# A change to a kernel

A Trainium2 kernel in Tile. Each change is traced through the code before it is run; then its result is given, and at the end why.

## The inputs

The reference program's inputs, by name, type and shape:

~~~text
x: float32 [6250, 128]
src: int32 [100000]
dst: int32 [100000]
edge_type_32: int32 [100000]
node_type_16: int32 [6250]
L0_gnn_Wk: float32 [2, 16, 128, 128]
L0_gnn_Wq: float32 [2, 16, 128, 128]
L0_gnn_Wv: float32 [2, 16, 128, 128]
L0_gnn_Wa: float32 [2, 16, 128, 128]
L0_gnn_Watt: float32 [2, 8, 32, 16, 16]
L0_gnn_Wmsg: float32 [2, 8, 32, 16, 16]
L0_gnn_pri: float32 [2, 8, 32]
L0_gnn_skip: float32 [2, 16]
L0_gnn_ln_g: float32 [2, 128]
L0_gnn_ln_b: float32 [2, 128]
L0_gnn_ff_w: float32 [128, 128]
L0_gnn_ff_b: float32 [128]
~~~

## The kernel

This version passes the check below. Parts that the changes do not touch are left out, as marked.

~~~python
from contextlib import ExitStack
import concourse.bass as bass
import concourse.tile as tile
from concourse import mybir
from concourse.bass import ds
from concourse.masks import make_identity
from concourse._compat import with_exitstack
F32 = mybir.dt.float32
BF16 = mybir.dt.bfloat16
I32 = mybir.dt.int32
AF = mybir.ActivationFunctionType
ALU = mybir.AluOpType
AX = mybir.AxisListType
PSUM = bass.MemoryType.PSUM
DRAM = bass.MemoryType.DRAM
P = 128
J = 17
BIG = 1.0e30
LN_EPS = 1e-5
SB = 4
NC = 4
BINS = P // NC
# ... lines 23 to 28 stand in the diff
def blocks_and_slots(n, lam):
    import math
    tail, p, below = [], math.exp(-lam), 0.0
    for d in range(int(20 * lam) + 60):
        tail.append(max(1.0 - below, 0.0))
        below += p
        p *= lam / (d + 1)
    low = bins_of_degrees(lam)
    def most(mean):
        return mean + 4.0 * math.sqrt(mean) + 1.0
    many = next(d for d in range(low + 1, len(tail)) if most(n * tail[d]) <= P)
    assert many - low < BINS
    deepest = max(d for d in range(len(tail)) if n * tail[d] >= 5e-4)
    of_class = [n / NC * ((1.0 if d <= low else tail[d]) - tail[many]) for d in range(many)]
    own = int((of_class[0] - 4.0 * math.sqrt(of_class[0])) // P)
    def beyond(mean, dev, room):
        u = (mean - room) / dev
        at, up = math.exp(-u * u / 2) / math.sqrt(2 * math.pi), (1 + math.erf(u / 2 ** 0.5)) / 2
        m = dev * (u * up + at)
        return m, math.sqrt(max(dev * dev * ((u * u + 1) * up + u * at) - m * m, 0.0))
    left = []
    for mean in of_class:
        m, dev = beyond(mean, math.sqrt(mean), own * P)
        some = 1.0 if m > 1e-3 else 0.0
        one = NC * m + 4.0 * math.sqrt(NC) * dev + some
        m, dev = beyond(own * P, math.sqrt(mean), mean)
        share = mean * NC / n
        two = (mean * NC + 4.0 * math.sqrt(n * share * max(1 - share, 0.0) + 1.0) - NC * own * P
               + NC * m + 4.0 * math.sqrt(NC) * dev + 1.0)
        left.append(min(one, two) if some else one)
    rest = -(-int(n - NC * own * P - n * tail[many] + 4.0 * math.sqrt(n * tail[many]) + 1.0) // P)
    def slots(counts, b):
        return max([1] + [d for d in range(1, many) if counts[d] > b * P + 0.5])
    return (many, own, [slots([most(m) for m in of_class], b) for b in range(own)], [deepest],
            [slots(left, b) for b in range(rest)])
def windows_of_types(n, pad, types, width):
    import math
    low, high = [0], [0]
    for t in range(1, types):
        share = t / types
        mean, dev = pad + n * share, math.sqrt(n * share * (1 - share))
        low.append(max(0, int((mean - 5.0 * dev) // P) * P))
        high.append(int(mean + 5.0 * dev) + 1)
    assert n / types + pad + 5.0 * math.sqrt(n / types) <= width
    return low, high
@with_exitstack
def kernel_body(
    ctx: ExitStack,
    tc: tile.TileContext,
    x: bass.AP,
    src: bass.AP,
    dst: bass.AP,
    etype: bass.AP,
    ntype: bass.AP,
    Wk: bass.AP,
    Wq: bass.AP,
    Wv: bass.AP,
    Wa: bass.AP,
    Watt: bass.AP,
    Wmsg: bass.AP,
    pri: bass.AP,
    skip: bass.AP,
    ln_g: bass.AP,
    ln_b: bass.AP,
    ff_w: bass.AP,
    ff_b: bass.AP,
    out: bass.AP,
):
    nc = tc.nc
    N, D = out.shape
    NP = x.shape[0]
    NT = NP // P
    EC = src.shape[1]
    NCH = EC // J
    L, TY, _, _ = Wk.shape
    _, H, RT, HS, _ = Watt.shape
    HP = H // 2
    TG = RT // 16
    TC = TY // NC
    LOW = bins_of_degrees(P * EC / N)
    MANY, CB, own_slots, top_slots, rest_slots = blocks_and_slots(N, P * EC / N)
    KB = own_slots * NC + top_slots + rest_slots
    NB = len(KB)
# ... lines 112 to 121 left out
    assert D == P and H * HS == D and H == 8 and HS == 16 and EC % J == 0 and NP > N and L == 2
    assert max(KB) * H + P <= 512 and max(KB) <= P and min(KB) >= CH and NR >= NP and NB <= P and TY == NC * TC
# ... lines 124 to 152 left out
    bdk = wts.tile([P, RT, 2 * HS], F32, name="bdk")
    bdv = wts.tile([P, RT, 2 * HS], F32, name="bdv")
# ... lines 155 to 162 left out
    def load_edge_weights(l):
        nc.vector.memset(bdk, 0.0)
        nc.vector.memset(bdv, 0.0)
        for h in range(H):
            s = slice(h * HS, (h + 1) * HS)
            c = slice((h % 2) * HS, (h % 2 + 1) * HS)
# ... lines 169 to 171 left out
            (nc.scalar if l else nc.sync).dma_start(prit[s, :],
                                                    pri[l, h:h + 1, :].to_broadcast([HS, RT]))
    def scale_edge_weights():
        nc.vector.tensor_scalar(prit, prit, 1.0 / float(HS) ** 0.5, None, op0=ALU.mult)
        nc.vector.tensor_tensor(bdk, bdk, prit.unsqueeze(2).to_broadcast([P, RT, 2 * HS]),
# ... lines 177 to 182 left out
    def load_later():
# ... lines 184 to 189 left out
        nc.sync.dma_start(ffb, ff_b.unsqueeze(0))
# ... lines 191 to 214 left out
    def table_block(pool, ps_pool, kT, vT, i, share, bufs, store, w=1):
        for tg in range(TG):
            tt = slice(tg * 16, (tg + 1) * 16)
            st = pool.tile([P, 16, 2 * D], F32, name="st", bufs=bufs)
            for half, (yT, bd) in enumerate(((kT, bdk), (vT, bdv))):
                for hp in range(0, HP, w):
                    pt = ps_pool.tile([P, w, SB * P], F32, name="tb").rearrange(
                        "p b (t c) -> p b t c", t=16)
                    for b in range(w):
                        s = slice((hp + b) * 2 * HS, (hp + b + 1) * 2 * HS)
                        nc.tensor.matmul(pt[:, b], yT[s, i * P:(i + 1) * P], bd[s, tt, :],
                                         start=True, stop=True)
                    c0 = half * D + hp * 2 * HS
                    to = st[:, :, c0:c0 + w * 2 * HS].rearrange("p t (b c) -> p b t c", b=w)
# ... lines 229 to 294 left out
    nc.vector.tensor_tensor(ty1, ntf.unsqueeze(1).to_broadcast([P, TY, NT]),
                            colf[:, :TY].unsqueeze(2).to_broadcast([P, TY, NT]), op=ALU.is_equal)
# ... lines 297 to 315 left out
    nc.vector.tensor_reduce(place, got_t.rearrange("p (t i) -> p i t", t=TY), axis=AX.X, op=ALU.add)
# ... lines 317 to 326 left out
    for i0 in range(0, NT, 17):
        sl = slice(i0, min(i0 + 17, NT))
        k = sl.stop - sl.start
        nc.vector.tensor_tensor(col1[:, sl, 1], placeb[:, 1, sl].unsqueeze(2).to_broadcast([P, k, NT]),
                                colb[:, :NT].unsqueeze(1).to_broadcast([P, k, NT]), op=ALU.is_equal)
        nc.vector.tensor_tensor(col1[:, sl, 0], col1[:, sl, 1],
                                colb[:, sl].unsqueeze(2).to_broadcast([P, k, NT]), op=ALU.mult)
        nc.vector.tensor_scalar(col1[:, sl, 1], col1[:, sl, 1], rowf, None, op0=ALU.mult)
        nc.vector.tensor_tensor(row1[:, sl], placeb[:, 0, sl].unsqueeze(2).to_broadcast([P, k, P]),
                                colb.unsqueeze(1).to_broadcast([P, k, P]), op=ALU.is_equal)
# ... lines 337 to 354 left out
    nc.vector.tensor_reduce(odd_t[:, 1], cnt_t.rearrange("p (t i) -> p t i", t=TY),
                            axis=AX.X, op=ALU.add)
    nc.vector.tensor_scalar(odd_t[:, 1], odd_t[:, 1], float(WIN), None, op0=ALU.is_gt)
    odd = pp.tile([P, 1], F32, name="odd")
    nc.vector.tensor_reduce(odd, odd_t.rearrange("p a t -> p (a t)"), axis=AX.X, op=ALU.max)
# ... lines 360 to 364 left out
    nc.vector.tensor_reduce(nfalls[:, 0:1], falls, axis=AX.X, op=ALU.add)
# ... lines 366 to 378 left out
    def ordered(got, deg):
# ... lines 380 to 391 left out
        got.append((deg, ptr))
        yield
    def degrees_any(got):
# ... lines 395 to 403 left out
        for c in range(NCH):
# ... lines 405 to 407 left out
            nc.vector.tensor_tensor(ol, lob[:, cols].unsqueeze(2).to_broadcast([P, J, P]),
                                    colb.unsqueeze(1).to_broadcast([P, J, P]), op=ALU.is_equal)
            nc.vector.tensor_tensor(oh, hib[:, cols].unsqueeze(2).to_broadcast([P, J, NT]),
                                    colb[:, :NT].unsqueeze(1).to_broadcast([P, J, NT]),
# ... lines 412 to 417 left out
    def degrees(got):
# ... lines 419 to 436 left out
        for c0 in range(0, NEAR, SB):
# ... lines 438 to 449 left out
            nc.vector.tensor_tensor(ol, at[:, 0, sl].unsqueeze(2).to_broadcast([P, SB, P]),
                                    colf.unsqueeze(1).to_broadcast([P, SB, P]), op=ALU.is_equal)
            oh = pp2.tile([P, SB, 2, NT], BF16, name="rhb")
            nc.vector.tensor_tensor(oh[:, :, 1], at[:, 1, sl].unsqueeze(2).to_broadcast([P, SB, NT]),
                                    colf[:, :NT].unsqueeze(1).to_broadcast([P, SB, NT]),
                                    op=ALU.is_equal)
            for h in range(2):
                nc.vector.tensor_tensor(oh[:, :, h], oh[:, :, 1],
                                        nears[:, h].unsqueeze(2).to_broadcast([P, SB, NT]),
# ... lines 459 to 474 left out
    with tc.If(unsorted > 0):
        found = []
        for _ in degrees_any(found):
            pass
# ... lines 479 to 482 left out
        with tc.For_i(0, EC, 1) as j:
# ... lines 484 to 489 left out
            nc.gpsimd.indirect_dma_start(
                out=c0, out_offset=None, in_=cnt[:],
                in_offset=bass.IndirectOffsetOnAxis(ap=pair[:, 0:1], axis=0))
# ... lines 493 to 499 left out
            nc.vector.tensor_reduce(n_same, same, axis=AX.X, op=ALU.add)
            n_prior = pp.tile([P, 1], F32, name="n_prior")
            nc.vector.tensor_reduce(n_prior, prior, axis=AX.X, op=ALU.add)
# ... lines 503 to 514 left out
            to = pp.tile([P, 1], I32, name="to")
            nc.vector.tensor_tensor(to, df, spare, op=ALU.add)
            nc.gpsimd.indirect_dma_start(
                out=cnt[:], out_offset=bass.IndirectOffsetOnAxis(ap=to[:, 0:1], axis=0),
                in_=c1, in_offset=None)
            nc.gpsimd.indirect_dma_start(
                out=order[:], out_offset=bass.IndirectOffsetOnAxis(ap=pos[:, 0:1], axis=0),
# ... lines 522 to 535 left out
    with tc.manual_schedule(engines={mybir.EngineType.Pool}):
        def rank_order():
# ... lines 538 to 557 left out
            def keys_of(i0, k):
                oc = pp2.tile([P, SB, P], BF16, name="oc")
                nc.vector.tensor_tensor(
                    oc[:, :k], keyb[:, i0:i0 + k].unsqueeze(2).to_broadcast([P, k, P]),
                    colb.unsqueeze(1).to_broadcast([P, k, P]), op=ALU.is_equal)
# ... lines 563 to 574 left out
            nc.vector.tensor_reduce(tot, hist, axis=AX.X, op=ALU.add)
# ... lines 576 to 657 left out
            room = pp.tile([P, NT], F32, name="past")
            for i0, k in superblocks(NT):
# ... lines 660 to 668 left out
                nc.vector.tensor_tensor(to[:, :k], oc[:, :k],
                                        shifts.unsqueeze(1).to_broadcast([P, k, P]), op=ALU.mult)
                nc.vector.tensor_reduce(move[:, i0:i0 + k], to[:, :k], axis=AX.X, op=ALU.add)
# ... lines 672 to 674 left out
                nc.vector.tensor_reduce(rank[:, i0:i0 + k], at[:, :k], axis=AX.X, op=ALU.add)
                yield
            nc.vector.tensor_scalar(room, clsi, 1.0, float(CB * P), op0=ALU.add, op1=ALU.mult)
            nc.vector.tensor_tensor(room, rank, room, op=ALU.is_ge)
            nc.vector.tensor_tensor(move, move, room, op=ALU.mult)
# ... lines 680 to 696 left out
            for i0, k in superblocks(NT):
                sl = slice(i0, i0 + k)
                ol = pp2.tile([P, SB, P], F32, name="rl", bufs=1)
                nc.vector.tensor_tensor(
                    ol[:, :k], partf[:, 0, sl].unsqueeze(2).to_broadcast([P, k, P]),
                    colf.unsqueeze(1).to_broadcast([P, k, P]), op=ALU.is_equal)
                oh = pp2.tile([P, SB, NB], F32, name="rh", bufs=1)
                nc.vector.tensor_tensor(
                    oh[:, :k], partf[:, 1, sl].unsqueeze(2).to_broadcast([P, k, NB]),
                    colf[:, :NB].unsqueeze(1).to_broadcast([P, k, NB]), op=ALU.is_equal)
                ov = pp2.tile([P, SB, 4, NB], F32, name="rv", bufs=1)
                nc.vector.tensor_tensor(
                    ov[:, :k], oh[:, :k].unsqueeze(2).to_broadcast([P, k, 4, NB]),
                    say[:, sl].unsqueeze(3).to_broadcast([P, k, 4, NB]), op=ALU.mult)
# ... lines 711 to 737 left out
            yield "gathers"
            stored = []
            for i0, k in superblocks(NB):
                for b in range(i0, i0 + k):
                    nc.gpsimd.indirect_dma_start(
                        out=ell[:, KO[b]:KO[b] + KB[b]], out_offset=None, in_=kvs[:],
                        in_offset=bass.IndirectOffsetOnAxis(ap=start[:, b:b + 1], axis=0))
                    nc.vector.tensor_scalar(neg[:, KO[b]:KO[b] + KB[b]], colf[:, :KB[b]],
                                            degr[:, b:b + 1], -BIG, op0=ALU.is_ge, op1=ALU.mult)
                    if (b - i0) % 2 or b == i0 + k - 1:
                        yield "gathers"
                if stored:
                    nc.gpsimd.dma_start(*stored.pop())
                xr = tp.tile([P, SB, D], F32, name="xr")
                for i in range(k):
                    nc.gpsimd.indirect_dma_start(
                        out=xr[:, i, :], out_offset=None, in_=x,
                        in_offset=bass.IndirectOffsetOnAxis(ap=some[:, i0 + i:i0 + i + 1], axis=0))
                    if i % 2 or i == k - 1:
                        yield "gathers"
                stored.append((rows(xrd, i0, k), xr[:, :k]))
            nc.gpsimd.dma_start(*stored.pop())
            yield "done"
            onehot = pp.tile([P, NB, TY], F32, name="onehot")
            nc.vector.tensor_tensor(onehot, meta[:, 3].unsqueeze(2).to_broadcast([P, NB, TY]),
                                    colf[:, :TY].unsqueeze(1).to_broadcast([P, NB, TY]),
                                    op=ALU.is_equal)
            for l in range(L):
# ... lines 766 to 769 left out
                nc.vector.tensor_tensor(oa, onehot, sk.unsqueeze(1).to_broadcast([P, NB, TY]),
                                        op=ALU.mult)
                nc.vector.tensor_reduce(alpha[:, l], oa, axis=AX.X, op=ALU.add)
# ... lines 773 to 776 left out
            room = pp.tile([P, NB], F32, name="room")
            for b in range(NB):
                nc.vector.memset(room[:, b:b + 1], float(KB[b]))
# ... lines 780 to 782 left out
            nc.vector.tensor_tensor(room, degr, room, op=ALU.is_gt)
            nc.vector.tensor_reduce(two[:, 0:1], room, axis=AX.X, op=ALU.max)
            nc.vector.tensor_tensor(two[:, 0:1], two[:, 0:1], full, op=ALU.max)
            nc.vector.tensor_reduce(two[:, 1:2], degr, axis=AX.X, op=ALU.max)
# ... lines 787 to 790 left out
            nc.vector.tensor_reduce(most, two_ps, axis=AX.X, op=ALU.max)
# ... lines 792 to 805 left out
        def fetch(end):
            while fetched[0] < min(end, NT):
                g = fetched[0]
                nc.gpsimd.indirect_dma_start(
                    out=ring[:, g % TY, :], out_offset=None, in_=x,
                    in_offset=bass.IndirectOffsetOnAxis(ap=inv[:, g:g + 1], axis=0))
                fetched[0] += 1
        def linears0(got, t):
            b0, b1, _ = spans(t)
            old = spans(t - 1)[1] if t else b0
            n = b1 - old
            fetch(b1)
            at = nc.values_load(shift_t[0:1, t:t + 1], engines=engines, min_val=0,
                                max_val=HI[t] - LO[t],
                                skip_runtime_bounds_check_because="held between 0 and the most")
            yield
            hT, kT, vT = (tp.tile([P, w], F32, name=name)
                          for name, w in (("hT", WB * P), ("kT", WC), ("vT", WC)))
            if t + 1 < TY and HI[t + 1] - LO[t] > WIN:
                for yT in (kT, vT):
                    nc.gpsimd.memset(yT[:, WIN:HI[t + 1] - LO[t]], 0.0)
            if t:
                was = spans(t - 1)[0] * P
                for to, of, end in ((hT, held[0], old * P), (kT, held[1], HI[t]),
                                    (vT, held[2], HI[t])):
                    nc.vector.tensor_copy(to[:, :end - LO[t]], of[:, LO[t] - was:end - was])
            yield
            for i0 in range(0, n, SB):
                k = min(SB, n - i0)
                tr = tlin.tile([P, SB * P], F32, name="l0")
                for i in range(k):
                    nc.tensor.transpose(tr[:, i * P:(i + 1) * P],
                                        ring[:, (old + i0 + i) % TY, :], ident)
                c0 = (old - b0 + i0) * P
                nc.scalar.copy(hT[:, c0:c0 + k * P], tr[:, :k * P])
                yield
            if b1 == NT and (b1 - b0) * P < HI[t] - LO[t] + WIN:
                nc.vector.memset(hT[:, (b1 - b0) * P:], 0.0)
            for i, yT in enumerate((kT, vT)):
                ps = tlin.tile([P, SB * P], F32, name=f"l{i}")
                nc.tensor.matmul(ps, wkqv[:, i, t, :], hT[:, ds(at, WIN)], start=True, stop=True)
                yield
                if i:
                    nc.vector.tensor_copy(yT[:, ds(at, WIN)], ps)
                else:
                    nc.scalar.copy(yT[:, ds(at, WIN)], ps)
                yield
            held.clear()
            held.update(enumerate((hT, kT, vT)))
            got.append((kT, vT))
        load_later()
        tables0 = []
        def put0(st, tg, b):
            put = nc.gpsimd.indirect_dma_start(
                out=tabs[0].rearrange("(n t) c -> n (t c)", t=16),
                out_offset=bass.IndirectOffsetOnAxis(ap=rows1[:, tg, b:b + 1], axis=0),
                in_=st.rearrange("p t c -> p (t c)"), in_offset=None,
                bounds_check=NP * TG - 1, oob_is_err=False)
            for other in tables0:
                tc.declare_no_dep(put.ins, other.ins, reason="rows of other nodes")
            tables0.append(put)
        got, stage = [], ""
        for _ in linears0(got, 0):
            pass
        for t in range(TY):
            b0, _, b1 = spans(t)
            beside = linears0(got, t + 1) if t + 1 < TY else iter(())
            for b in range(b0, b1):
                def store(tg, st, b=b):
                    put0(st, tg, b)
                    fetch(min(b + AHEAD, fetched[0] + 1))
                share = (1,) if stage in ("gathers", "done") else ()
                for half, _ in enumerate(table_block(tp, tnb, *got[t], b - b0, share, STB0, store)):
                    next(beside, None)
                    for _ in range(2 if half % 2 and stage is None else
                                   1 if half % 2 or stage != "gathers" else 0):
                        stage = next(ranking, "done")
            for _ in beside:
                pass
        for _ in ranking:
            pass
    prep.close()
    def arm(fast):
        puts = []
        outs_put, results = [], []
        STB = 3 if fast else 2
        room = [0]
        turn = [0]
        ep = ctx2.enter_context(tc.tile_pool(name="ep", bufs=2))
# ... lines 895 to 900 stand in the diff
        tps = ctx2.enter_context(tc.tile_pool(name="tps", bufs=3, space=PSUM))
        sbs = []
        if fast:
            mixed = [(NC * CB + i0, k, range(TY)) for i0, k in superblocks(1 + RB)]
            for c in range(NC):
                for i0, k in reversed(list(superblocks(CB))):
                    sbs.append((c * CB + CB - i0 - k, k, range(c * TC, (c + 1) * TC)))
                sbs += mixed[c * len(mixed) // (NC - 1):(c + 1) * len(mixed) // (NC - 1)]
        else:
            sbs = [(i0, k, range(TY)) for i0, k in superblocks(NB)]
        def types_of(i0, k):
            ntb = npl.tile([P, SB * P], BF16, name="ntb", bufs=4)
            nc.sync.dma_start(
                ntb[:, :k * P],
                typed.rearrange("b p -> (b p)")[i0 * P:(i0 + k) * P].unsqueeze(0)
                .to_broadcast([P, k * P]))
            return ntb
        def old_rows(of, i0, k, tag):
            hr = npl.tile([P, SB, D], F32, name="hr", tag=tag)
            nc.sync.dma_start(hr[:, :k], rows(of, i0, k))
            return hr
        def q_rows(ps, k, tag):
            qT = npl.tile([P, SB * P], F32, name="qT", tag="th")
            nc.scalar.copy(qT[:, :k * P], ps[:, :k * P])
            yield
            tq = transposed(nps, lambda i: qT[:, i * P:(i + 1) * P], k)
            q = ep.tile([P, SB, D], F32, name="q", tag=tag, bufs=2 if tag == "q" else 1)
            nc.scalar.copy(q[:, :k].rearrange("p i d -> p (i d)"), tq[:, :k * P])
            return q
        def queries0(got, i0, k, types):
            ntb, hr = types_of(i0, k), old_rows(xrd, i0, k, "hq")
            hT = transposed(nps, lambda i: hr[:, i, :], k)
            yield
            ps = nps.tile([P, SB * P], F32, name="nb")
            typed_linear(npl, types, ntb, hT, k * P, [(ps, wq0)])
            yield
            q = yield from q_rows(ps, k, "q")
            got.append((q, ntb))
        def queries1(got, i0, k, types):
            q = ep.tile([P, SB, D], F32, name="q")
            nc.sync.dma_start(q[:, :k], rows(qrd[1], i0, k))
            got.append((q, types_of(i0, k)))
            yield
        def edges(l):
            queries = queries1 if l else queries0
            got, work, pieces = [], [], []
            for _ in queries(got, *sbs[0]):
                pass
            def spread(work, gen, steps, slots):
                work.append([gen, steps / slots, 0.0])
            def tick(n):
                for of in (work, pieces):
                    if of:
                        w = of[0]
                        w[2] += w[1] * n
                        while w[2] >= 1.0:
                            w[2] -= 1.0
                            if next(w[0], of) is of:
                                of.pop(0)
                                break
            def rush(of, gen):
                while any(w[0] is gen for w in of):
                    for _ in of.pop(0)[0]:
                        pass
            def leave(n):
                for r in results:
                    r[0] -= n
                for _ in range(2):
                    if results and results[0][0] <= 0:
# ... lines 970 to 976 stand in the diff
                pair = tps.tile([P, 2, SB * P], F32, name="tb")
                nc.scalar.copy(pair[:, 1, :D], got[s][0][:, i, :])
                return pair[:, 1, :D], pair
            def finished(s, i, chunks, kvt, used, a, pair, sums, den):
                i0, k, _ = sbs[s]
                K = KB[i0 + i]
                av = a[:, :K, :]
                nc.vector.tensor_tensor(
                    av, av, neg[:, KO[i0 + i]:KO[i0 + i] + K].unsqueeze(2)
                    .to_broadcast([P, K, H]), op=ALU.add)
                yield
                m = ep.tile([P, H], F32, name="m")
                nc.vector.tensor_reduce(m, av.rearrange("p k h -> p h k"), axis=AX.X, op=ALU.max)
                yield
                nc.vector.tensor_tensor(av, av, m.unsqueeze(1).to_broadcast([P, K, H]),
                                        op=ALU.subtract)
                w = av if l == 0 else pair[:, 1, D:D + K * H].rearrange("p (k h) -> p k h", h=H)
                nc.scalar.activation(w, av, AF.Exp)
                yield
                yield
                nc.vector.tensor_reduce(den[:, i, :], w.rearrange("p k h -> p h k"),
                                        axis=AX.X, op=ALU.add)
                if l == 0:
                    acc = ep.tile([P, CH, D], F32, name="acc", bufs=1)
                else:
                    acc = pair[:, 0].rearrange("p (k c) -> p k c", k=CH)
                late = []
                for j in range(len(chunks) + 1):
                    more = []
                    if j < len(chunks):
                        j0, j1 = chunks[j]
                        v = kvt[j][:, :, D:]
# ... lines 1009 to 1020 stand in the diff
                    for v in late:
                        n = v.shape[1]
                        nc.vector.tensor_tensor(acc[:, :n], v, acc[:, :n], op=ALU.add)
                    late = more
                    for r in used[:j]:
                        r[2] = True
                    yield
                nc.vector.tensor_reduce(sums[:, i, :], acc.rearrange("p k c -> p c k"),
                                        axis=AX.X, op=ALU.add)
                if i == k - 1:
                    spread(work, nodes(l, *sbs[s], sums, den, got[s][1], lambda gen: table(s, gen)),
                           36 if l else 27 + (12 if len(sbs[s][2]) > TC else 0), pace(s + 1))
            def pace(s):
                s = min(s, len(sbs) - 1)
                return slots(s) - 0.5 * KB[sbs[s][0]]
            tables = {}
            def table(s, gen):
                if gen is None:
                    if s - 2 in tables:
                        rush(pieces, tables[s - 2])
                else:
                    tables[s] = gen
                    spread(pieces, gen, 8 * sbs[s][1] + 4, (1.0 if s + 4 < len(sbs) else 0.6) * slots(min(s + 2, len(sbs) - 1)))
            before = iter(())
            q, pair = query(0, 0)
            for s, (i0, k, types) in enumerate(sbs):
                asked = None
                if s + 1 < len(sbs):
                    asked = queries(got, *sbs[s + 1])
                    spread(work, asked, 6, 0.5 * KB[i0])
                sums = ep.tile([P, SB, D], F32, name="sums")
                den = ep.tile([P, SB, H], F32, name="den")
                for i in range(k):
                    b = i0 + i
                    K = KB[b]
                    a = ep.tile([P, max(KB), H], F32, name="a")
                    if SLOTS - room[0] < CH:
                        room[0] = 0
                    most = min(K, SLOTS - room[0])
                    chunks = []
                    for k0, k1 in ((0, most), (most, K)):
                        n = -(-(k1 - k0) // MOST)
                        chunks += [(k0 + (k1 - k0) * j // n, k0 + (k1 - k0) * (j + 1) // n)
                                   for j in range(n)]
                    kvt, used = [], []
                    then = []
                    def step(end=False):
                        if next(before, then) is then and not then:
                            if i + 1 < k:
                                then.append(query(s, i + 1))
                            elif asked and (end or work == [] or all(w[0] is not asked
                                                                     for w in work)):
                                rush(work, asked)
                                then.append(query(s + 1, 0))
                    for j0, j1 in chunks:
# ... lines 1076 to 1084 stand in the diff
                        kvt.append(kv)
                        for j in range(j0, j1):
                            at = KO[b] + j
# ... lines 1088 to 1094 stand in the diff
                                        mybir.DependencyInfo(mybir.DependencyClass.Sync,
# ... lines 1096 to 1109 stand in the diff
                    for _ in before:
                        pass
                    if not then:
# ... lines 1113 to 1118 stand in the diff
                put_out(*results.pop(0)[1])
            while work or pieces:
                for of in (work, pieces, pieces, pieces):
                    if of and next(of[0][0], of) is of:
                        of.pop(0)
            while results:
                put_out(*results.pop(0)[1])
        def normalized(acc, den, i0, k):
            rd = ep.tile([P, SB, H], F32, name="rd")
            nc.vector.reciprocal(rd[:, :k], den[:, :k])
            yield
            nc.vector.tensor_tensor(
                rd[:, :k], rd[:, :k],
                nonempty[:, i0:i0 + k].unsqueeze(2).to_broadcast([P, k, H]), op=ALU.mult)
            yield
            hag = ep.tile([P, SB, D], F32, name="hag", bufs=1)
            nc.vector.tensor_tensor(
                hag[:, :k].rearrange("p i (h d) -> p (i h) d", h=H),
                acc[:, :k].rearrange("p i (h d) -> p (i h) d", h=H),
                rd[:, :k].rearrange("p i h -> p (i h)").unsqueeze(2).to_broadcast([P, k * H, HS]),
                op=ALU.mult)
            return hag
        def rstd_of(mv, k):
            rs = npl.tile([P, SB], F32, name="rs")
            nc.scalar.activation(rs[:, :k], mv[:, :k, 1], AF.Ln, bias=eps)
            v = npl.tile([P, SB], F32, name="v")
            nc.vector.tensor_scalar(v[:, :k], mv[:, :k, 1], LN_EPS, -0.5, op0=ALU.add, op1=ALU.mult)
            yield
            nc.scalar.activation(rs[:, :k], rs[:, :k], AF.Exp, scale=-0.5)
            yield
            t = npl.tile([P, SB], F32, name="t")
            nc.vector.tensor_tensor(t[:, :k], rs[:, :k], rs[:, :k], op=ALU.mult)
            yield
            nc.vector.tensor_tensor(t[:, :k], t[:, :k], v[:, :k], op=ALU.mult)
            yield
            nc.vector.scalar_tensor_tensor(rs[:, :k], t[:, :k], 1.5, rs[:, :k],
                                           op0=ALU.add, op1=ALU.mult)
            yield
            return rs
        def stats(mv, what, k):
            bn = npl.tile([P, SB, 6], F32, name="bn")
            for i in range(k):
                nc.vector.bn_stats(bn[:, i], what(i))
            yield
            for i in range(k):
                nc.vector.bn_aggr(mv[:, i, :], bn[:, i])
            yield
        def nodes(l, i0, k, types, sums, den, ntb, table):
            n = k * P
            last = l == L - 1
            final = fast and i0 == sbs[-1][0]
            hr = old_rows(hrd if last else xrd, i0, k, "hr")
            hag = yield from normalized(sums, den, i0, k)
            hT = transposed(nps, lambda i: hag[:, i, :], k)
            yield
            y = nps.tile([P, SB * P], F32, name="nb")
            typed_linear(npl, types, ntb, hT, n, [(y, wa)])
            yield
            th = npl.tile([P, SB * P], F32, name="th")
            nc.scalar.activation(th[:, :n], y[:, :n], AF.Tanh, scale=0.5)
            hb = npl.tile([P, SB, D], F32, name="hb")
            for i in range(k):
                nc.scalar.activation(hb[:, i, :], hr[:, i, :], AF.Copy,
                                     scale=beta[:, l, i0 + i:i0 + i + 1])
            yield
            nc.vector.scalar_tensor_tensor(th[:, :n], th[:, :n], 1.0, y[:, :n],
                                           op0=ALU.add, op1=ALU.mult)
            t2 = transposed(nps, lambda i: th[:, i * P:(i + 1) * P], k)
            yield
            hs = npl.tile([P, SB, D], F32, name="hs")
            mv = npl.tile([P, SB, 2], F32, name="mv")
            for i in range(k):
                nc.vector.scalar_tensor_tensor(
                    hs[:, i, :], t2[:, i * P:(i + 1) * P], alpha[:, l, i0 + i:i0 + i + 1],
                    hb[:, i, :], op0=ALU.mult, op1=ALU.add)
            yield
            yield from stats(mv, lambda i: hs[:, i, :], k)
            rs = yield from rstd_of(mv, k)
            for i in range(k):
                nc.vector.scalar_tensor_tensor(hs[:, i, :], hs[:, i, :], mv[:, i, 0:1], gt[:, l],
# ... lines 1199 to 1209 left out
            if not last:
                if fast and i0 == sbs[0][0]:
                    scale_edge_weights()
                if fast and len(types) > TC:
                    h2 = npl.tile([P, SB * P], F32, name="h2", tag="hb")
# ... lines 1215 to 1218 left out
                    for js in ((0, 1), (2,)):
                        outs += [nps.tile([P, SB * P], F32, name="nb") for _ in js]
                        for t, xm in masked(npl, types, ntb, h2, n):
# ... lines 1222 to 1226 left out
                        for j in js:
                            if j < 2:
                                to = npl.tile([P, SB * P], F32, name=f"kvT{j}", bufs=2)
                                nc.scalar.copy(to[:, :n], outs[j][:, :n])
                                outs[j] = to
                elif fast:
                    xms = list(masked(npl, types, ntb, hT, n))
# ... lines 1234 to 1236 left out
                    for j in range(3):
                        ps = nps.tile([P, SB * P], F32, name="nb")
                        outs.append(ps)
# ... lines 1240 to 1243 left out
                        if j < 2:
                            to = npl.tile([P, SB * P], F32, name=f"kvT{j}", bufs=2)
                            nc.scalar.copy(to[:, :n], ps[:, :n])
                            outs[j] = to
                else:
                    outs = [nps.tile([P, SB * P], F32, name="nb") for _ in range(3)]
                    typed_linear(npl, types, ntb, hT, n, [(outs[j], wkqv[:, j]) for j in range(3)])
                    for j in range(2):
                        to = npl.tile([P, SB * P], F32, name=f"kvT{j}", bufs=2)
# ... lines 1253 to 1259 left out
            h2 = npl.tile([P, SB * P], F32, name="h2", tag="th")
# ... lines 1261 to 1271 left out
            o = npl.tile([P, SB * P], F32, name="o", tag=f"kvT{turn[0]}", bufs=2).rearrange(
                "p (i d) -> p i d", i=SB)
            for i in range(k):
                nc.vector.tensor_scalar(o[:, i, :], f[:, i * P:(i + 1) * P], mv[:, i, 0:1],
                                        rs[:, i:i + 1], op0=ALU.subtract, op1=ALU.mult)
                if fast and not final:
                    results.append([HELD + 2 * i, (o, i0, i)])
                else:
                    put_out(o, i0, i)
        def pieces_of(i0, k, kT, vT, share):
            late = []
            def scatter(tg, st, b):
                put = nc.gpsimd.indirect_dma_start(
                    out=tabs[1].rearrange("(n t) c -> n (t c)", t=16),
                    out_offset=bass.IndirectOffsetOnAxis(ap=row2[:, tg, b:b + 1], axis=0),
                    in_=st.rearrange("p t c -> p (t c)"), in_offset=None,
                    bounds_check=NP * TG - 1, oob_is_err=False)
                if fast:
                    for other in puts:
                        tc.declare_no_dep(put.ins, other.ins, reason="rows of other nodes")
                    puts.append(put)
            def steps(gen):
                for _ in gen:
                    for _ in range(2):
                        for what in late:
                            what[0] -= 1
                        while late and late[0][0] <= 0:
                            scatter(*late.pop(0)[1])
                        yield
            for i in range(k):
                def store(tg, st, b=i0 + i):
                    late.append([3, (tg, st, b)])
                yield from steps(table_block(ep, tps, kT, vT, i, share, STB, store,
                                             2 if fast else 1))
            while late:
                yield from steps(iter((0,)))
        def put_out(o, i0, i):
            b = i0 + i
            put = nc.gpsimd.indirect_dma_start(
                out=out, out_offset=bass.IndirectOffsetOnAxis(ap=node[:, b:b + 1], axis=0),
                in_=o[:, i, :], in_offset=None, bounds_check=N - 1, oob_is_err=False)
            if fast:
                for other in outs_put:
                    tc.declare_no_dep(put.ins, other.ins, reason="rows of other nodes")
                outs_put.append(put)
        def edges_any(l):
            with tc.tile_pool(name="sp", bufs=1) as sp:
                if l == 0:
                    for i0, k, types in sbs:
                        got = []
                        for _ in queries0(got, i0, k, types):
                            pass
# ... lines 1324 to 1327 left out
                den = sp.tile([P, NB, H], F32, name="sden")
                m = sp.tile([P, NB, H], F32, name="sm")
# ... lines 1330 to 1337 left out
                with tc.For_i(0, rounds, 1):
                    for b in range(NB):
                        ki = sp.tile([P, 1], I32, name="ki", bufs=2)
                        nc.gpsimd.indirect_dma_start(
                            out=ki, out_offset=None, in_=kvs[:],
                            in_offset=bass.IndirectOffsetOnAxis(ap=pos[:, b:b + 1], axis=0))
                        kv = sp.tile([P, 2 * D], F32, name="skv", bufs=2)
                        nc.gpsimd.indirect_dma_start(
                            out=kv, out_offset=None, in_=tabs[l][:],
                            in_offset=bass.IndirectOffsetOnAxis(ap=ki[:, 0:1], axis=0))
# ... lines 1348 to 1350 left out
                        nc.vector.tensor_tensor(kv[:, :D], kv[:, :D], qa[:, b, :], op=ALU.mult)
                        e = sp.tile([P, 2, H], F32, name="se", bufs=2)
                        a = sp.tile([P, H], F32, name="sa", bufs=2)
                        nc.vector.tensor_reduce(a, kv[:, :D].rearrange("p (h d) -> p h d", h=H),
                                                axis=AX.X, op=ALU.add)
                        nc.vector.tensor_scalar(a, a, off, None, op0=ALU.add)
                        mn = sp.tile([P, H], F32, name="smn", bufs=2)
# ... lines 1358 to 1364 left out
                        for what, w in ((acc[:, b, :], e[:, 0]), (kv[:, D:], e[:, 1])):
                            v = what.rearrange("p (h d) -> p h d", h=H)
                            nc.vector.tensor_tensor(
                                v, v, w.unsqueeze(2).to_broadcast([P, H, HS]), op=ALU.mult)
                        nc.vector.tensor_tensor(acc[:, b, :], acc[:, b, :], kv[:, D:], op=ALU.add)
# ... lines 1370 to 1373 left out
                for i0, k, types in sbs:
                    made = []
                    for _ in nodes(l, i0, k, types, acc[:, i0:i0 + k], den[:, i0:i0 + k],
                                   types_of(i0, k), made.append):
                        pass
                    for gen in made:
                        for _ in gen:
                            pass
        if not fast:
            for i0, k in superblocks(NT):
                n = k * P
                hr = old_rows(x, i0, k, "hr")
                nti4 = npl.tile([P, SB * P], I32, name="nti4")
                nc.sync.dma_start(
                    nti4[:, :n], ntype[i0 * P:i0 * P + n].unsqueeze(0).to_broadcast([P, n]))
                hT = transposed(nps, lambda i: hr[:, i, :], k)
                outs = [nps.tile([P, SB * P], F32, name="nb") for _ in range(2)]
                typed_linear(npl, range(TY), nti4, hT, n, [(outs[j], wkqv[:, j]) for j in range(2)])
                for j in range(2):
                    to = npl.tile([P, SB * P], F32, name=f"kvT{j}", bufs=2)
                    nc.scalar.copy(to[:, :n], outs[j][:, :n])
                    outs[j] = to
                for i in range(k):
# ... lines 1397 to 1401 left out
                    for _ in table_block(ep, tps, outs[0], outs[1], i, (), STB, store):
                        pass
# ... lines 1404 to 1431 left out
def kernel(**inputs):
# ... lines 1433 to 1450 left out
    for name, a in given.items():
        arrays[f"in_{name}_dram"] = a
        args.append(nc.dram_tensor(f"in_{name}_dram", a.shape, mybir.dt.from_np(a.dtype),
                                   kind="ExternalInput").ap())
    args.append(nc.dram_tensor("out_0_dram", (n, d), F32, kind="ExternalOutput").ap())
# ... lines 1456 to 1459 left out
~~~

## The check

Each version is built for the chip and then run in the instruction-level simulator with its race detector on. The run must end, and the outputs must be finite and agree with the reference within bounds. A version can fail by a data race, a semaphore race, a deadlock, NaN or inf, wrong values, a read of memory that it has not written, or a refusal by the build. The simulator fills memory that was never written with NaN and refuses most reads of bytes that still belong to an earlier tile. Tile gives a tile its slot at its first write; tiles of one tag take their slots in the order in which the code first writes them, while other ready work may be reordered; a deadlock over slots is found when the kernel is built.

## Change 1, to the kernel above

~~~diff
--- before.py
+++ after.py
@@ -23,6 +23,7 @@
 CH = 4
 MOST = 8
 SLOTS = 50
+LANES = 8
 HELD = 5 + SLOTS // CH
 def bins_of_degrees(lam):
     return max(0, int(lam - 3.0 * lam ** 0.5))
@@ -895,6 +896,7 @@
         npl = ctx2.enter_context(tc.tile_pool(name="npl", bufs=1))
         if fast:
             kvr = npl.tile([P, SLOTS, 2 * D], F32, name="kv")
+        mark = npl.tile([1, 1], F32, name="mark")
         eps = npl.tile([P, 1], F32, name="eps")
         nc.vector.memset(eps, LN_EPS)
         nps = ctx2.enter_context(tc.tile_pool(name="nps", bufs=2 if fast else 5, space=PSUM))
@@ -970,7 +972,31 @@
                         put_out(*results.pop(0)[1])
             def slots(s):
                 return sum(KB[b] for b in range(sbs[s][0], sbs[s][0] + sbs[s][1]))
-            live = []
+            live, issued, pending = [], [], []
+            def by_mark(ins, gets):
+                for n, get in gets:
+                    if n + LANES <= marked[1]:
+                        tc.declare_no_dep(ins.ins, get.ins, reason="landed ahead of the mark")
+                return ins
+            def scores(kv, q, a, j0, j1, gets):
+                kk = kv[:, :, :D]
+                product = by_mark(nc.vector.tensor_tensor(
+                    kk, kk, q.unsqueeze(1).to_broadcast([P, j1 - j0, D]), op=ALU.mult), gets)
+                if gets and gets[0][0] + LANES <= marked[1]:
+                    tc.add_manual_dep(
+                        product.ins, marked[0].ins.name,
+                        mybir.DependencyInfo(mybir.DependencyClass.Sync,
+                                             mybir.DependencyReason.DATA),
+                        reason="a mark behind later gathers")
+                yield
+                nc.vector.tensor_reduce(
+                    a[:, j0:j1, :], kk.rearrange("p k (h d) -> p k h d", h=H),
+                    axis=AX.X, op=ALU.add)
+            def flush():
+                while pending:
+                    for _ in pending.pop():
+                        pass
+            marked = [None, 0]
             def query(s, i):
                 if l == 0:
                     return got[s][0][:, i, :], None
@@ -1009,12 +1035,12 @@
                         parts = [(0, j1 - j0)] if j else [
                             (k0, min(k0 + CH, j1 - j0)) for k0 in range(0, j1 - j0, CH)]
                         for k0, k1 in parts:
-                            nc.vector.tensor_tensor(
+                            by_mark(nc.vector.tensor_tensor(
                                 (v[:, k0:k1] if j or k0 else acc[:, :k1])
                                 .rearrange("p k (h d) -> p k h d", h=H),
                                 v[:, k0:k1].rearrange("p k (h d) -> p k h d", h=H),
                                 w[:, j0 + k0:j0 + k1, :].unsqueeze(3)
-                                .to_broadcast([P, k1 - k0, H, HS]), op=ALU.mult)
+                                .to_broadcast([P, k1 - k0, H, HS]), op=ALU.mult), used[j][3])
                         more = [v[:, k0:min(k0 + CH, j1 - j0)]
                                 for k0 in range(0 if j else CH, j1 - j0, CH)]
                         yield
@@ -1076,9 +1102,10 @@
                         c = j1 - j0
                         for r in [r for r in live if r[0] < room[0] + c and r[1] > room[0]]:
                             while not r[2]:
+                                flush()
                                 next(before)
                             live.remove(r)
-                        live.append([room[0], room[0] + c, False])
+                        live.append([room[0], room[0] + c, False, []])
                         used.append(live[-1])
                         kv = kvr[:, room[0]:room[0] + c]
                         room[0] = (room[0] + c) % SLOTS
@@ -1088,7 +1115,9 @@
                             get = nc.gpsimd.indirect_dma_start(
                                 out=kv[:, j - j0, :], out_offset=None, in_=tabs[l][:],
                                 in_offset=bass.IndirectOffsetOnAxis(ap=ell[:, at:at + 1], axis=0))
+                            issued[0:1] = [issued[0] + 1 if issued else 1]
                             if l == 1:
+                                used[-1][3].append((issued[0], get))
                                 for put in puts:
                                     tc.add_manual_dep(
                                         get.ins, put.ins.name,
@@ -1096,14 +1125,15 @@
                                                              mybir.DependencyReason.DATA),
                                         reason="rows of the table")
                                 puts.clear()
-                        kk = kv[:, :, :D]
-                        nc.vector.tensor_tensor(
-                            kk, kk, q.unsqueeze(1).to_broadcast([P, c, D]), op=ALU.mult)
+                        made = scores(kv, q, a, j0, j1, used[-1][3])
+                        if l == 1:
+                            marked[:] = nc.gpsimd.memset(mark, 0.0), issued[0]
+                            pending.insert(0, made)
+                            made = pending.pop() if len(pending) > 1 else iter(())
+                        next(made, None)
                         for r in range(c):
                             if r == c // 3:
-                                nc.vector.tensor_reduce(
-                                    a[:, j0:j1, :], kk.rearrange("p k (h d) -> p k h d", h=H),
-                                    axis=AX.X, op=ALU.add)
+                                next(made, None)
                             step()
                             tick(1.0)
                         leave(c / CH)
@@ -1113,6 +1143,7 @@
                         step(end=True)
                     before = finished(s, i, chunks, kvt, used, a, pair, sums, den)
                     q, pair = then[0] if then else (None, None)
+            flush()
             for _ in before:
                 pass
             while results:
~~~

### Trace

1. Hunks in order.
   - `LANES = 8` is a new constant.
   - `mark`, a `[1, 1]` F32 tile, is added to `npl`. That costs four bytes a partition before padding.
   - `live = []` becomes `live, issued, pending`, and `by_mark`, `scores`, `flush` and `marked` are new. They touch the `kv` slices of `kvr`, the tile `a` and the dependencies on gathers.
   - The value product in `finished` is wrapped in `by_mark(..., used[j][3])`.
   - The ring reuse loop calls `flush()` before `next(before)`, and `live` entries gain a fourth field.
   - Gathers are counted in `issued`, and at `l == 1` they are recorded in the chunk's list.
   - The direct product and reduce become the generator `scores`. At `l == 1` a Pool memset of `mark` follows a chunk's gathers, and the generator is held back by one chunk through `pending`.
   - `flush()` is added after the loop over `sbs`.

2. Names and operands.
   - `issued[0:1] = [issued[0] + 1 if issued else 1]` makes the list `[1]` on the first trip and replaces element 0 afterwards, so it counts 1, 2, 3.
   - `marked` is bound after the definitions of `by_mark` and `scores`, but before any call of them. The closure finds it.
   - `marked[:] = nc.gpsimd.memset(mark, 0.0), issued[0]` stores the instruction and the count. A Pool memset into SBUF is legal, since the Trainium skill's GPSIMD page lists `memset` among that engine's operations.
   - No space question arises from a `[1, 1]` tile.

3. Layer 0 by hand.
   - `used[-1][3]` stays empty, so `by_mark` loops over nothing and the manual dependency is skipped.
   - `made` is the chunk's own generator. `next(made, None)` emits the product, and at `r == c // 3` the second `next` emits the reduce into `a[:, j0:j1, :]`.
   - This is the old order. `finished` is created only after the last chunk's loop, so every column of `a` has its writer by then. Layer 0 is unchanged.

4. Layer 1: do the removed dependencies leave a gather unordered before its product?
   - `by_mark` drops the edge to gather `n` only when `n + LANES <= marked[1]`. The product then gets a Sync dependency on the newest mark.
   - Take chunks of 8. Chunk 0 holds gathers 1 to 8, and its product is emitted after chunk 1's gathers, with `marked[1] = 16`. All of 1 to 8 satisfy `n + 8 <= 16`.
   - The memset does not read what those gathers write. Pool issue order alone does not prove that a gather landed: the Trainium skill's DMA page says the ordering an author has is the completion semaphore.
   - The scheme therefore needs gather `n + 8` to wait on Pool for gather `n` on a reused lane, and it needs the memset to stay behind the gathers on Pool. The printed lines show neither the lane assignment nor, in this arm, a fixed Pool order. This remains a possible race, undecided here.

5. The value product has no dependency on a mark of its own.
   - Each gather of its chunk was either kept as an edge of that chunk's score product or covered by that product's mark.
   - The value product comes after the score product by the chain product, reduce, subtract, `Exp`, provided the scores really precede `finished`. That proviso is the next question.

6. Layer 1, first trips: which instruction writes `a` for the last chunk of a block, and when is it emitted?
   - Let block 0 have one chunk of 8, as an example. After its gathers, `pending.insert(0, made)` gives length 1, so `made = iter(())` and nothing is emitted. The loop over `r` runs 8 times with `before = iter(())`.
   - After the chunks come `for _ in before`, perhaps `step(end=True)`, and then `before = finished(s, i, chunks, ...)`. No `flush()` stands between the chunk loop and this line. The only one outside the reuse loop follows the whole loop over `sbs`.
   - So `finished` exists while the generator that scores block 0's chunk is still in `pending`.

7. Block 1, first chunk.
   - Its gathers are issued and its generator is inserted. `len(pending) > 1` is now true, so `made` is block 0's last chunk. `next(made, None)` runs to the `yield` in `scores`, which emits only the product. The reduce is not yet emitted.
   - The loop then tests `if r == c // 3:` at `r = 0`. For this to hold at once, `c` must be below 3.
   - Can the first chunk be that small? The line `if SLOTS - room[0] < CH: room[0] = 0` leaves at least 4 slots, and the assertion has `min(KB) >= CH`, so `most >= 4`. With `n = -(-most // MOST)`, sizes 4 to 8 give one chunk of that size, and 9 gives 4 and 5. Hence `c >= 4` and `c // 3 >= 1`.
   - At `r = 0` the test fails and `step()` runs first. It calls `next(before, then)`, which enters `finished` for block 0.

8. What that first entry emits.
   - Before its first `yield`, `finished` runs `nc.vector.tensor_tensor(av, av, neg[...], op=ALU.add)` with `av = a[:, :K, :]`. It reads all K columns.
   - The last chunk's columns `a[:, j0:j1, :]` have no earlier writer. The scores come from the reduce in `scores`, which comes at `r = c // 3`, later in the same loop.
   - With several chunks, the earlier columns are written and the last chunk's are not. With one chunk, none is written.
   - Could scheduling save it? The add comes first in code order, so dependency tracking sees a read followed by a later write. The reduce is ordered after the add, not before it.

9. Could the reuse branch call `flush()` in time?
   - It sits under `while not r[2]`, for `live` entries that overlap the new range in the ring.
   - Going from block 0 to block 1, the ring holds 50 slots. The branch fires only if the new chunk wraps onto unfinished ones, which needs blocks filling the ring.
   - A block whose successor's first chunk meets no unfinished range has no flush. With blocks well under 50 slots this occurs repeatedly. The exact `KB` values come from `blocks_and_slots` and are not worked out here, yet `HELD = 5 + SLOTS // CH` and the ring design presume several chunks held at once.

10. What the read finds.
    - `a = ep.tile([P, max(KB), H], F32, name="a")` takes a slot of the rotating tag `a` in `ep`, which has two buffers. Layer 0 used those slots for its own blocks.
    - The unwritten columns therefore still hold bytes of an earlier tile, which the simulator refuses. Were they fresh, they would be NaN and also never written. Either way the first event is a read of data this tile never wrote.

11. Remaining places, briefly.
    - The late reduce overwrites the columns to which `neg` was already added, so masked slots would lose their `-BIG`. That would be wrong values, but only downstream of the refused read.
    - The last `flush()` precedes the final `for _ in before`, so the last block alone is in the right order.
    - In the slow arm `mark` is defined without a printed write, and `finished` is not reached from `edges_any`.

12. Weighing.
    - The early read of `a` follows from plain code order, on every schedule, at a layer 1 block change without ring overlap. The mark scheme is only a possible race, resting on unseen lane behaviour.
    - The forecast is that the run stops on a read of bytes in `a` that still belong to an earlier tile. A race report from the removed gather dependencies is the second possibility, and NaN the third.

Verdict before the run: it reads memory that it has not written, or goes out of bounds (chance of passing: 4 in 100).

### Result

The version read memory that it had not written, or went out of bounds.

~~~text
RuntimeError: Attempt to read data for sbuf tensor a_14458 (id: 1469) accessed memory that's potentially conflicting with
  - a_12309 (line 1082, id: 1244)
~~~

## Trying a fix

Steps 6 to 10 found it: `a_14458` is the tile whose late score columns `finished` reads; the conflicting `a_12309`, with line 1082 and id 1244, is an earlier tile from `a = ep.tile`. The held reduce must precede the first `step()`; moving it keeps the delay across blocks.

~~~diff
--- before.py
+++ after.py
@@ -1133,5 +1133,5 @@
                         next(made, None)
                         for r in range(c):
-                            if r == c // 3:
+                            if r == (c // 3 if j0 or l == 0 else 0):
                                 next(made, None)
                             step()
~~~

At layer 1 a block's first chunk has `j0 == 0`, so the previous block's last reduce is emitted at `r = 0`, before `step()` enters `finished`. The ring branch and the end already call `flush()`. The order at layer 0 stays. The remaining risk is the mark: the memset has no printed edge to the gathers, so the scheduler may move it ahead of them, and the run may then report a race. Chance of passing: 62 in 100.

The patched version passed the check.

It was not run on a chip. The pass confirms that with the reduce emitted at `r = 0` the add in `finished` reads scores already written. The mark's order against the gathers drew no race report. The patch cures the fault and keeps the held chunk. It gives up only the steps between product and reduce at each layer 1 block's first chunk.

## Why change 1 failed

The deciding rule, from the check's description, is that most reads of bytes that still belong to an earlier tile are refused. Before the change, direct code put each reduce inside its own chunk's loop, before `finished` existed. By code order a chip would be harmed too (not run): the add takes stale scores, as does the maximum where `c // 3` is 2, and the late reduce removes the `-BIG` already added.

The trace in hindsight. The trace's forecast was right, and steps 6 to 8 decided it. The numbers recount: 8 + 8 = 16 in step 4, and 9 slots split into 4 and 5 in step 7.

Step 11 claims more than the printed lines show in "the last block alone is in the right order": where the reuse loop meets an unfinished range at a block's first chunk, its `flush()` precedes `next(before)`, so the block before it is also in order. Step 9 had named that branch.

How often step 9's branch fires rests on unprinted `KB` values; the result shows at least one block change without it. The mark doubt of step 4 drew no race report in the patched version, which passed the check; that is no proof for a chip.

To carry over. When work is deferred through a generator, check at each boundary that each of its writes is emitted before the consumer's first read of those bytes, counting every `yield` between them.
